# Two attention layers, each followed by a routed mixture-of-experts layer

A Trainium2 kernel in raw Bass, and a series of changes to it. Each change is traced through the code, then its result is given.

Five engine queues run one hand-synchronised program, ordered by counting semaphores. The tensor engine writes products to PSUM (`bank[...]`, `wide`), the vector and scalar engines evacuate them, GPSIMD computes powers and scatters rows by indirect DMA, and the sync queue loads tiles. As the first attention's sums finish, `residual_a(u)` adds each 512-column sum in `wide` to `xres`, and then a routing pass over `NG` = 4 groups runs `means`, `spread`, `norm`, `choose`, `count` and `place` on the vector engine against `turn_v`, `affinity` and `rank` on the tensor engine. Rows are then sorted by expert, run through `ffn(0)` and written to `x_dram`, from which `xres` is reloaded. The second attention is a software pipeline of 32 steps with the second routing pass interleaved, and `ffn(1)` ends the kernel.

## The inputs

The reference program's inputs, by name, type and shape:

~~~text
L0_attn_a_x: float32 [8, 256, 128]
L0_attn_a_Wq: float32 [128, 128]
L0_attn_a_bq: float32 [128]
L0_attn_a_Wk: float32 [128, 128]
L0_attn_a_bk: float32 [128]
L0_attn_a_Wv: float32 [128, 128]
L0_attn_a_bv: float32 [128]
L0_attn_a_Wo: float32 [128, 128]
L0_attn_a_bo: float32 [128]
L0_attn_b_W_K: float32 [16, 64, 128]
L0_attn_b_W_Q: float32 [16, 64, 128]
L0_attn_b_W_V: float32 [16, 64, 128]
L0_attn_b_W_O: float32 [128, 1024]
L0_ffn_centroids: float32 [8, 128]
L0_ffn_ln_g: float32 [8, 128]
L0_ffn_ln_b: float32 [8, 128]
L0_ffn_w1: float32 [8, 512, 128]
L0_ffn_b1: float32 [8, 512]
L0_ffn_w2: float32 [8, 128, 512]
L0_ffn_b2: float32 [8, 128]
~~~

## The kernel

This version passes the check below. Parts that the changes do not touch are left out, as marked.

~~~python
from contextlib import ExitStack
import concourse.bass as bass
from concourse import mybir
F32 = mybir.dt.float32
BF16 = mybir.dt.bfloat16
I32 = mybir.dt.int32
ALU = mybir.AluOpType
ACT = mybir.ActivationFunctionType
AX = mybir.AxisListType
P = 128
NB = 8
L = 256
T = L // P
NT = NB * T
D = 128
EPS = 1e-5
HA = 16
DHA = D // HA
OFFS = ((64, 32, 16, 8, 4, 2, 1, 0), (128, 64, 32, 16, 8, 4, 2, 1, 0))
ISCALE_A = float(DHA) ** -0.5
NU = NT // 4
UL = 4 * P
W_A = P + L
SLOTS = 10
CHUNK = 2 * NB * P
PRODS = 3
PAIRED = (((0, 0), (2, 0), (4, 0), (6, 0)), ((1, 0), (3, 0), (5, 0), (7, 0), (0, 1)))
ROUNDS = NB // 2
NR = T * ROUNDS
RP = 3
HB = 16
DHB = 64
NPAIR = HB // 2
STEPS = NPAIR // 2
RING = 4
BLOCKS = 3
MASKED = -1e30
NE = 8
F = 512
FC = F // P
NTOK = NB * L
NSLOT = (NTOK + NE * (P - 1)) // P
NDYN = NSLOT - NE
JMAX = NTOK // P - 1
GT = 4
NG = NT // GT
ROW = 2 * D + 2
WP = F + FC + 2
XR, WR, YR = 8, 4, 4
XS_AT = WR * WP + XR * ROW + 2 * F
SKIP = 4096.0
C_ID, C_BEFORE, C_CAUSAL, C_FIRST, C_UPTO = 0, 128, 256, 384, 392
C_SLOT = C_UPTO + NE * NE
C_NEXT = C_SLOT + NDYN
C_FULL = C_NEXT + NDYN
C_TOKEN = C_FULL + JMAX
C_PART = C_TOKEN + NT
C_REGION = C_PART + 1
C_COLS = C_REGION + GT * NE
def constants():
# ... lines 61 to 75 left out
    c[:, C_REGION:C_REGION + GT * NE] = np.tile(NTOK * e, GT)
# ... lines 77 to 87 left out
def view(tile, offset, dims, rows=P):
    step = tile[:].ap[0][0]
    return bass.AP(tile, offset, [[step, rows]] + [list(d) for d in dims])
# ... lines 91 to 93 left out
    def turn(self, b):
        assert self.n in (0, self.per)
        self.base, self.n = b * self.per, 0
# ... lines 97 to 104 left out
def hybrid_layer(nc, x_in, w_a, wo_a, b_a, bo_a, w_b, wo_b, cent, w1, w2, b2, sel_in, const, out):
    ctx = ExitStack()
    with ctx:
        def sb(name, shape, dt=F32):
            return ctx.enter_context(nc.sbuf_tensor(name, shape, dt))
        def sem(name):
            return ctx.enter_context(nc.semaphore(name))
        def sems(prefix, names):
            return [sem(prefix + n) for n in names.split()]
        ps = ctx.enter_context(nc.psum_tensor("ps", [P, 8 * 512], F32))
# ... lines 115 to 193 left out
        xs_dram = nc.dram_tensor("sorted_in", (NE * NTOK, ROW), F32, kind="Internal").ap()
        x_dram = nc.dram_tensor("after_ffn", (NTOK, D), F32, kind="Internal").ap()
# ... lines 196 to 225 left out
        def landed(k, s, ring, total=NSLOT):
            return 16 * (k * ((total - 1 - s % ring) // ring + 1) + s // ring)
# ... lines 228 to 239 left out
        def at(b, j):
            return (b + j // STEPS, j % STEPS)
        def nth(n):
            return n[0] * STEPS + n[1]
        def ok(n):
            return not isinstance(n[0], int) or 0 <= n[0] < NB
        def all_steps(step, lead, tail):
            for i in range(-lead, NB * STEPS + tail):
                step(*at(0, i))
        def group_at(n):
            return divmod(nth(n) - 2 * STEPS - 1, 2 * STEPS)
# ... lines 251 to 258 left out
        def least(b, n):
            return b if not isinstance(b, int) else min(b, n)
        def batch_at(place):
            return place % ROUNDS * 2 + place // ROUNDS
        def score_at(t, s):
# ... lines 264 to 273 left out
        def _(sp):
            xv = x_in.rearrange("b (t p) d -> t p b d", p=P)
            xr = xres[:].rearrange("p (n d) -> p n d", d=D)
            def load_x(i):
                sp.dma_start(xr[:, 4 * i:4 * i + 4, :], xv[i // 2][:, i % 2 * 4:i % 2 * 4 + 4, :]).then_inc(in_x[i], 16)
            load_x(0)
            sp.dma_start(cst[:], const).then_inc(in_c, 16)
            load_x(1)
            sp.dma_start(wa[:], w_a).then_inc(in_a, 16)
            sp.dma_start(ba[:], b_a).then_inc(in_a, 16)
            load_x(2)
            load_x(3)
            sp.dma_start(bo_r[:], bo_a).then_inc(in_a, 16)
            sp.dma_start(sel[:], sel_in).then_inc(in_a, 16)
            sp.dma_start(woa[:], wo_a).then_inc(in_a, 16)
            for dst, src in ((cent_s, cent), (wps, w1), (w2s, w2)):
                sp.dma_start(dst[:], src).then_inc(in_f, 16)
            sp.dma_start(b2s[:], bass.AP(b2.tensor, 0, [[0, P], [1, NE * D]])).then_inc(in_f, 16)
            for dst, src in ((wb, w_b), (wob, wo_b)):
                sp.dma_start(dst[:], src).then_inc(in_b, 16)
            sp.wait_ge(zeroed, 1)
            sp.dma_start(xs_dram.rearrange("(p n r) d -> p n (r d)", p=P, r=8),
                         view(zero, 0, [[0, NE * NTOK // P // 8], [1, 8 * ROW]])).then_inc(filled, 16)
            def slots(k):
                def load(s):
                    need(sp, f_ys, k * NSLOT + max(s - XR + 1, 0))
                    src = xs_dram[s * NTOK:s * NTOK + P, :] if s < NE else xs_dram[bass.ds(at_r[s - NE], P), :]
                    sp.dma_start(xs[s % XR][:], src).then_inc(f_ld[s % XR], 16)
                def load_w(d):
                    need(sp, f_y, k * NSLOT + (NE + d - WR + 1 if d >= WR else 0))
                    sp.dma_start(wring[d % WR][:], w1[:, bass.ds(at_w[d], WP)]).then_inc(f_wl[d % WR], 16)
                sp.wait_ge(f_sent, (k + 1) * NT * 16)
                for s in range(NE):
                    load(s)
                sp.wait_ge(f_tab, k + 1)
                at_r = loaded(first_r, mybir.EngineType.SP, NE * NTOK - P)
                at_w = loaded(own_wp, mybir.EngineType.SP, (NE - 1) * WP)
                for d in range(WR):
                    load_w(d)
                for s in range(NE, NSLOT):
                    load(s)
                    if s - NE >= WR + 3:
                        load_w(s - NE - 3)
                for d in range(NDYN - 3, NDYN):
                    load_w(d)
            slots(0)
            wait_all(sp, f_st, 0, NSLOT)
            bv = x_dram.rearrange("(b t p) d -> t p b d", p=P, t=T)
            for i in (0, 2, 1, 3):
                sp.dma_start(xr[:, 4 * i:4 * i + 4, :], bv[i // 2][:, i % 2 * 4:i % 2 * 4 + 4, :]).then_inc(in_x[i], 16)
            slots(1)
            wait_all(sp, f_st, 1, NSLOT)
        @block.gpsimd
        def _(pool):
            nc.gpsimd.memset(mhalf[:], -0.5)
            nc.gpsimd.memset(view(kT, 0, [[W_A, NB], [1, P]]), 0.0)
            nc.gpsimd.memset(view(vT, 0, [[W_A, NB], [1, P]]), 0.0)
            nc.gpsimd.memset(zero[:], 0.0)
            nc.gpsimd.memset(ones_bf[:], 1.0).then_inc(zeroed, 1)
            pool.wait_ge(zeroed, 1)
            for u in range(NU):
                pool.wait_ge(a_ve, u + 1)
                nc.gpsimd.tensor_tensor(rstd[:, 4 * u:4 * u + 4], veps[:, 4 * u:4 * u + 4], mhalf[:, 0:4],
                                        ALU.pow).then_inc(a_rs, 1)
            own = Own(pool, own_sum, 1)
            def add_up(r):
                own.turn(r)
                pool.wait_ge(a_pv, 3 * r + 2)
                need(pool, a_sum, r)
                o = r % RP * 2 * SLOTS * P
                own.after(nc.gpsimd.tensor_tensor(view(sum4, 0, [[4 * P, 2], [1, 4 * P]]),
                                                  view(pv, o, [[SLOTS * P, 2], [1, 4 * P]]),
                                                  view(pv, o + 4 * P, [[SLOTS * P, 2], [1, 4 * P]]), ALU.add))
                need(pool, a_y, r - RP + 1)
                nc.gpsimd.tensor_tensor(view(sum2, r % RP * 4 * P, [[2 * P, 2], [1, 2 * P]]),
                                        view(sum4, 0, [[4 * P, 2], [1, 2 * P]]),
                                        view(sum4, 2 * P, [[4 * P, 2], [1, 2 * P]]), ALU.add).then_inc(a_sum, 1)
            for r in range(NR):
                add_up(r)
            def powers(k, g):
                pool.wait_ge(f_ve, k * NG + g + 1)
                c = 2 * g * GT
                nc.gpsimd.tensor_tensor(rr[:, c:c + 2 * GT], vv[:, c:c + 2 * GT], mhalf[:, 0:2 * GT],
                                        ALU.pow).then_inc(f_rs, 1)
            def dispatch(k, g, tiles=range(GT)):
                n = k * NG + g + 1
                pool.wait_ge(f_row, n)
                pool.wait_ge(f_vh, n)
                pool.wait_ge(f_res, n)
                pool.wait_ge(f_al, n)
                for i in tiles:
                    t = g * GT + i
                    nc.gpsimd.indirect_dma_start(
                        out=xs_dram, out_offset=bass.IndirectOffsetOnAxis(ap=row[:, t:t + 1], axis=0),
                        in_=pack[:, t * ROW:(t + 1) * ROW], in_offset=None).then_inc(f_sent, 16)
            def give_back(k, s, place):
                q = s % YR
                pool.wait_ge(f_ys, k * NSLOT + s + 1)
                nc.gpsimd.indirect_dma_start(
                    out=place, out_offset=bass.IndirectOffsetOnAxis(ap=dest[q][:, 0:1], axis=0),
                    in_=ys[q][:], in_offset=None, bounds_check=NTOK - 1, oob_is_err=False).then_inc(f_st[q], 16)
            pool.wait_ge(filled, 16)
            for g in range(NG):
                powers(0, g)
            for g in range(NG):
                dispatch(0, g)
            for s in range(NSLOT):
                give_back(0, s, x_dram)
            for q in range(2):
                pool.wait_ge(n_ve, q + 1)
                nc.gpsimd.tensor_tensor(view(rstd, 4 * q, [[NB, T], [1, 4]]), view(veps, 4 * q, [[NB, T], [1, 4]]),
                                        view(mhalf, 0, [[4, T], [1, 4]]), ALU.pow).then_inc(n_rs, 1)
            def divide(b, j):
                n = (b, j)
                for x in range(2):
                    pool.wait_ge(b_r, 2 * nth(n) + x + 1)
                    for t in range(T):
                        px = view(pb, p_at(n, x, 0, t), [[BLOCKS * P, 2], [1, (t + 1) * P]])
                        last = nc.gpsimd.tensor_tensor(
                            px, px, view(prec, m_at(n, x) + t * 2, [[1, 2], [0, (t + 1) * P]]), ALU.mult)
                    last.then_inc(b_n, 1)
            def step(b, j):
                n = (b, j)
                divide(b, j)
                h, d = group_at(n)
                if 0 <= h < NG - 1 and d == 2:
                    powers(1, h)
                if 0 <= h < NG - 1 and d == 7:
                    dispatch(1, h, [0])
                if 1 <= h and d < GT - 1:
                    dispatch(1, h - 1, [d + 1])
            for i in range(XR):
                pool.wait_ge(f_ld[i], landed(1, i, XR))
            all_steps(step, 0, 0)
            dispatch(1, NG - 2)
            powers(1, NG - 1)
            dispatch(1, NG - 1)
            for s in range(NSLOT):
                give_back(1, s, out.rearrange("b l d -> (b l) d"))
        @block.scalar
        def _(act):
            def turned(u):
                act.wait_ge(a_xT, u + 1)
                need(act, a_proj, 3 * (u - 1))
                nc.scalar.copy(xnT[:, u % 2 * UL:(u % 2 + 1) * UL], bank[0]).then_inc(a_xTs, 1)
# ... lines 419 to 426 left out
            def sum_values():
                act.wait_ge(a_qkv, 3 * NU)
                for b in range(NB):
                    v = vT[:, window(0, b, 0):window(0, b, 0) + L]
                    last = nc.scalar.activation(v, v, ACT.Identity, accum_out=vsum[:, b:b + 1])
# ... lines 432 to 440 left out
            nc.scalar.copy(region[:], cst[0:1, C_REGION:C_REGION + GT * NE])
            nc.scalar.copy(causal[:], cst[:, C_CAUSAL:C_CAUSAL + P]).then_inc(in_r, 1)
            turned(0)
            act.wait_ge(in_a, 5 * 16)
# ... lines 445 to 452 left out
            for t in range(T):
                exps_a(t)
            def residual(k, g):
                n = k * NG + g + 1
                act.wait_ge(f_cf, n)
                for t in range(g * GT, (g + 1) * GT):
                    x = place_of(k, t) * D
                    last = nc.scalar.activation(pack[:, t * ROW + D:t * ROW + 2 * D], xres[:, x:x + D],
                                                ACT.Identity, bias=shift[:, t:t + 1], scale=plus[:, t:t + 1])
                last.then_inc(f_res, 1)
            def turned_v(k, g):
                n = k * NG + g
                act.wait_ge(f_vT, n + 1)
                need(act, f_aff, n)
                nc.scalar.copy(vTt[:], bank[k][:]).then_inc(f_vTs, 1)
            def exps(k, g):
                act.wait_ge(f_am, k * NG + g + 1)
                nc.scalar.activation(ea[:, g * GT:(g + 1) * GT], arg[:, g * GT:(g + 1) * GT],
                                     ACT.Exp).then_inc(f_ea, 1)
            def ffn(k):
                def normed(s):
                    m = k * NSLOT + s
                    tile, c = w1_of(s)
                    act.wait_ge(f_tx, m + 1)
                    need(act, f_h, m - 1)
                    if s >= NE:
                        act.wait_ge(f_wl[(s - NE) % WR], landed(k, s - NE, WR, NDYN) + 16)
                    nc.scalar.activation(xsT[s % 2][:], turned_ps[s % 2][:, 0:P], ACT.Identity,
                                         bias=tile[:, c + F + FC + 1:c + F + FC + 2],
                                         scale=tile[:, c + F + FC:c + F + FC + 1]).then_inc(f_xs, 1)
                def hidden(s):
                    m = k * NSLOT + s
                    tile, b = w1_of(s)
                    act.wait_ge(f_h, m + 1)
                    need(act, f_y, m - 1)
                    for c in (0, 1):
                        last = nc.scalar.activation(hT[s % 2][:, c * P:(c + 1) * P],
                                                    hid_act[s % 2][:, c * P:(c + 1) * P], ACT.Relu,
                                                    bias=tile[:, b + F + c:b + F + c + 1])
                    last.then_inc(f_ha, 1)
                normed(0)
                normed(1)
                for s in range(NSLOT):
                    hidden(s)
                    if s + 2 < NSLOT:
                        normed(s + 2)
            for g in range(NG + 1):
                if g < NG:
                    residual(0, g)
                    turned_v(0, g)
                if g > 0:
                    exps(0, g - 1)
            act.wait_ge(in_f, 4 * 16)
            ffn(0)
            def exp_b(n, x):
                act.wait_ge(b_mx, 2 * nth(n) + x + 1)
                for hh in range(2):
                    for t in range(T):
                        o, m = p_at(n, x, hh, t), m_at(n, x) + t * 2 + hh
                        c = (2 * x + hh) * 512 + t * P
                        last = nc.scalar.activation(pb[:, o:o + (t + 1) * P], wide[:, c:c + (t + 1) * P], ACT.Exp,
                                                    bias=nmax[:, m:m + 1], accum_out=psum[:, m:m + 1])
                last.then_inc(b_e, 1)
            def copy_p(n, x, hh):
                act.wait_ge(b_t, 4 * nth(n) + 2 * x + 2 - hh)
                need(act, b_pv, nth(n))
                c = (2 * x + hh) * BLOCKS * P
                nc.scalar.copy(pT[:, c:c + BLOCKS * P], bank[hh][:, 0:BLOCKS * P]).then_inc(b_pa, 1)
            def step(b, j):
# ... lines 522 to 526 left out
                    exp_b(n1, 0)
                if ok(n):
                    copy_p(n, 1, 1)
                if ok(n1):
                    exp_b(n1, 1)
                h, d = group_at(n)
                if 0 <= h < NG - 1 and d == 3:
                    turned_v(1, h)
                    residual(1, h)
                if 0 <= h < NG - 1 and d == 5:
                    exps(1, h)
            act.wait_ge(f_sent, NT * 16)
            all_steps(step, 1, 0)
            residual(1, NG - 1)
            turned_v(1, NG - 1)
            exps(1, NG - 1)
            ffn(1)
        @block.tensor
        def _(pe):
# ... lines 546 to 552 left out
            def project(u):
                pe.wait_ge(a_xTs, u + 1)
                for i, dst in enumerate((bank[1], bank[2], jb)):
                    need(pe, a_qkv, 3 * (u - 1) + i + 1)
                    nc.tensor.matmul(dst, wa[:, i * D:(i + 1) * D], xnT[:, u % 2 * UL:(u % 2 + 1) * UL], start=True,
# ... lines 558 to 579 left out
            def expand(i):
# ... lines 581 to 593 left out
                last.then_inc(a_ex, 1)
            def out_a(r):
                t, k = r // ROUNDS, r % ROUNDS
                pe.wait_ge(a_sum, r + 1)
                pe.wait_ge(a_pv, 3 * r + 3)
                if k % 2 == 0:
                    need(pe, a_x, r // 2 - 1)
                    nc.tensor.matmul(wide[:, o_bank(r):o_bank(r) + 512], view(cst, C_ID, [[0, P]], rows=1),
                                     view(bo_r, 0, [[0, 4], [1, D]], rows=1), start=True, stop=False,
                                     skip_group_check=True)
                for j in range(2):
                    o = o_bank(r) + (2 * k + j) % 4 * P
                    q = (r % RP * 2 + j) * 2 * P
                    slots = [sum2[:, q + s * P:q + (s + 1) * P] for s in range(2)]
                    for s in range(8, rest(t) + 1):
                        c = (r % RP * 2 + j) * SLOTS * P + s * P
                        slots.append(pv[:, c:c + P])
                    for i, slot in enumerate(slots):
                        last = nc.tensor.matmul(wide[:, o:o + P], slot, woa[:],
                                                start=False, stop=i == len(slots) - 1,
                                                skip_group_check=True)
                last.then_inc(a_y, 1)
# ... lines 616 to 618 left out
            pe.wait_ge(in_a, 5 * 16)
            for u in range(NU):
                project(u)
                if u + 2 < NU:
                    turn_xn(u + 2)
            for c in range(len(PAIRED[0])):
                score(0, c)
            for c in range(len(PAIRED[1])):
# ... lines 627 to 630 left out
                score(1, c)
            pe.wait_ge(a_qkv, 3 * NU)
            for i in range(3 * NR):
                expand(i)
                if i >= 8 and i % 3 == 2:
                    out_a((i - 8) // 3)
                if i == 8:
                    total(1)
            out_a(NR - 2)
            out_a(NR - 1)
            def turn_v(k, g):
                pe.wait_ge(f_vh, k * NG + g + 1)
                need(pe, f_vTs, k * NG + g)
                for i in range(GT):
                    t = g * GT + i
                    last = nc.tensor.transpose(bank[k][:, i * P:(i + 1) * P], pack[:, t * ROW:t * ROW + D], ident)
                last.then_inc(f_vT, 1)
            def affinity(k, g):
                pe.wait_ge(f_vTs, k * NG + g + 1)
                for i in range(GT):
                    c = aff_at[k][g] + i * NE
                    last = nc.tensor.matmul(wide[:, c:c + NE], vTt[:, i * P:(i + 1) * P], cent_s[:], start=True, stop=True)
                last.then_inc(f_aff, 1)
            def rank(k, g):
                pe.wait_ge(f_oh, k * NG + g + 1)
                need(pe, f_hs, k * NG + g)
                need(pe, f_row, k * NG + g - 1)
                c = g * GT * NE
                to, at = wide, rank_at[k][g]
                nc.tensor.matmul(to[:, at:at + GT * NE], before[:], onehot[:, c:c + GT * NE], start=True,
                                 stop=False, skip_group_check=True)
                for i in range(GT - 1):
                    nc.tensor.matmul(view(to, at + (i + 1) * NE, [[NE, GT - 1 - i], [1, NE]]), ones_bf[:],
                                     view(onehot, c + i * NE, [[0, GT - 1 - i], [1, NE]]), start=False, stop=False,
                                     skip_group_check=True)
                for h in range(g):
                    nc.tensor.matmul(view(to, at, [[NE, GT], [1, NE]]), ones_bf[:],
                                     view(hsum, h * NE, [[0, GT], [1, NE]]), start=False, stop=False,
                                     skip_group_check=True)
                nc.tensor.matmul(to[:, at:at + GT * NE], ones_bf[0:1, :], region[:], start=False, stop=True,
                                 skip_group_check=True).then_inc(f_rank, 1)
            def totals(k):
                pe.wait_ge(f_hs, (k + 1) * NG)
                for h in range(NG):
                    last = nc.tensor.matmul(wide[:, total_at:total_at + NE], ones_bf[:],
                                            hsum[:, h * NE:(h + 1) * NE], start=h == 0, stop=h == NG - 1)
                last.then_inc(f_total, 1)
            def ffn(k):
# ... lines 679 to 695 left out
                def output(s):
                    m = k * NSLOT + s
                    pe.wait_ge(f_ha, m + 1)
                    pe.wait_ge(f_hv, m + 1)
                    need(pe, f_ys, m - 1)
                    for c in range(FC):
                        w = w2s[:, s * F + c * D:s * F + (c + 1) * D] if s < NE else \
                            w2s[:, bass.ds(at_e[s - NE] + c * D, D)]
                        last = nc.tensor.matmul(wide[:, s % 2 * 512:s % 2 * 512 + D], hT[s % 2][:, c * P:(c + 1) * P], w,
                                                start=c == 0, stop=c == FC - 1)
                    last.then_inc(f_y, 1)
# ... lines 707 to 709 left out
                    hidden(s)
                    if s + 2 < NSLOT:
                        turn_x(s + 2)
                    if s > 0:
                        if s - 1 == NE - 2:
                            pe.wait_ge(f_tab, k + 1)
                            at_e = loaded(own_w2, mybir.EngineType.PE, (NE - 1) * F)
                        output(s - 1)
                output(NSLOT - 1)
            pe.wait_ge(a_x, NU)
            pe.wait_ge(in_r, 1)
            pe.wait_ge(in_f, 4 * 16)
            for g in range(NG + 1):
                if g < NG:
                    turn_v(0, g)
                    affinity(0, g)
                if g > 0:
                    rank(0, g - 1)
            totals(0)
            ffn(0)
            def turn_xb(b):
                pe.wait_ge(b_xn, b + 1)
                need(pe, b_pa, 3 * STEPS * b - 6)
                for t in range(T):
                    last = nc.tensor.transpose(bank[1][:, t * P:(t + 1) * P], xn[:, t * D:(t + 1) * D], ident)
                last.then_inc(b_xT, 1)
            def project_qk(n, x):
                need(pe, b_qk, 2 * nth(n) + x)
                if n[1] == 0:
                    pe.wait_ge(b_xTs, n[0] + 1)
# ... lines 740 to 743 left out
            def project_v(n, b, i):
                need(pe, b_z, nth(n))
                need(pe, b_v, nth(n) + 2)
                c = 2 * HB * DHB + i // 2 * 512
                nc.tensor.matmul(bank[2][:], xnT[:, i % 2 * P:(i % 2 + 1) * P], wb[:, c:c + 512], start=True,
                                 stop=True).then_inc(b_vp, 1)
            def out_proj_b(n):
                need(pe, b_z, nth(n))
                if ok(n):
                    pe.wait_ge(b_pd, nth(n) + 1)
                for t in range(T):
                    for p in range(NPAIR):
# ... lines 756 to 758 left out
            def scores_b(n, x):
                pe.wait_ge(b_qk, 2 * nth(n) + x + 1)
                need(pe, b_e, 2 * nth(n) + x - 1)
                r = (n[1] % 2 * 2 + x) * 2 * L
# ... lines 763 to 775 left out
            def turn_p(n, x):
                pe.wait_ge(b_n, 2 * nth(n) + x + 1)
                for hh in (1, 0):
                    if x == 1:
                        pe.wait_ge(b_pa, 3 * nth(n) + 2 - hh)
                    elif hh == 1:
                        need(pe, b_pa, 3 * nth(n))
# ... lines 783 to 800 left out
            def values_b(n):
                pe.wait_ge(b_pa, 3 * nth(n) + 3)
                pe.wait_ge(b_pd, nth(n) + 1)
                pe.wait_ge(b_v, least(nth(n) + 3, NB * STEPS))
                need(pe, b_z, nth(n))
                for x in range(2):
# ... lines 807 to 814 left out
            def step(b, j):
# ... lines 816 to 834 left out
                if 0 <= h < NG - 1 and d == 3:
                    pe.wait_ge(b_pa, 3 * nth(n) + 3)
                    turn_v(1, h)
                if 0 <= h < NG - 1 and d == 4:
                    pe.wait_ge(b_pd, nth(n) + 1)
                    affinity(1, h)
                if 0 <= h < NG - 1 and d == 6:
                    pe.wait_ge(b_pd, nth(n) + 1)
                    rank(1, h)
                if j == 1 and some(b + 1):
# ... lines 845 to 858 left out
        def _(dve):
            def xtile(b, t):
                return xres[:, bass.ds((t * NB + b) * D, D)]
            def statistics(tiles, cols, done):
                for t in tiles:
                    last = nc.vector.bn_stats(stat[:, t * 6:(t + 1) * 6], xres[:, t * D:(t + 1) * D])
# ... lines 865 to 898 left out
            def less_max(t):
# ... lines 900 to 904 left out
                nc.vector.tensor_tensor(view(ex, t * SLOTS * P, [[P, n], [1, P]]),
                                        view(wide, score_at(t, 0), [[P, n], [1, P]]),
                                        view(smax, t * P, [[0, n], [1, P]]), ALU.subtract).then_inc(a_lm, 1)
            def differences(t):
                n, e = rest(t), t * SLOTS * P
                dve.wait_ge(a_e, t + 1)
                all_e = view(ex, e, [[P, n], [1, P]])
                nc.vector.tensor_tensor(all_e, all_e, view(ex, e + n * P, [[0, n], [1, P]]),
                                        ALU.subtract).then_inc(a_df, 1)
            def weights(t):
                n, e = rest(t), t * SLOTS * P
                dve.wait_ge(a_z, t + 1)
                e0 = ex[:, e + n * P:e + (n + 1) * P]
                smo.after(nc.vector.scalar_tensor_tensor(zall[:], e0, float(L), wide[:, t * 512:t * 512 + P], ALU.mult,
                                                         ALU.add))
                smo.after(nc.vector.reciprocal(zinv[:], zall[:]))
                w = view(ex, e, [[P, n + 1], [1, P]])
                nc.vector.tensor_tensor(w, w, view(zinv, 0, [[0, n + 1], [1, P]]), ALU.mult).then_inc(a_w, 1)
            def weigh_values(i):
                r, c = i // 3, i % 3
                t, k = r // ROUNDS, r % ROUNDS
# ... lines 926 to 941 left out
                last.then_inc(a_pv, 1)
            def residual_a(u):
                r = 2 * u + 1
                dve.wait_ge(a_y, r + 1)
                xu = xres[:, u * UL:(u + 1) * UL]
                nc.vector.tensor_tensor(xu, xu, wide[:, o_bank(r):o_bank(r) + UL], ALU.add).then_inc(a_x, 1)
            def quarter(u):
                dve.wait_ge(in_x[u], 16)
                statistics(range(4 * u, 4 * u + 4), [[1, 4]], a_ve)
            quarter(0)
            for u in range(NU):
                if u + 1 < NU:
                    quarter(u + 1)
                norm_a(u)
# ... lines 956 to 959 left out
            less_max(0)
            products(1, 2)
            differences(0)
            products(1, 3)
            products(1, 4)
            weights(0)
            less_max(1)
            dve.wait_ge(a_qkv, 3 * NU)
            dve.wait_ge(a_vs, 1)
            for r in range(NR):
                for c in range(3):
                    weigh_values(3 * r + c)
                if r == 1:
                    differences(1)
                if r == 2:
                    weights(1)
                if r in (3, 5, 7):
                    residual_a((r - 3) // 2)
            residual_a(NU - 1)
            fo = Own(dve, own_f, 1000)
            fo.turn(0)
            def experts_of(tile, lo, n):
                return tile[:, lo * NE:(lo + n) * NE].rearrange("p (t e) -> p t e", e=NE)
            def means(k, g):
                lo = g * GT
                for t in range(lo, lo + GT):
                    x = place_of(k, t) * D
                    last = nc.vector.bn_stats(stat[:, t * 6:(t + 1) * 6], xres[:, x:x + D])
                fo.after(last)
                for t in range(lo, lo + GT):
                    last = nc.vector.bn_aggr(fmv[:, t * 2:(t + 1) * 2], stat[:, t * 6:(t + 1) * 6])
                fo.after(last)
            def spread(g):
                lo = g * GT
                var = view(fmv, 2 * lo + 1, [[2, GT]])
                one, two = vv[:, 2 * lo:2 * lo + GT], vv[:, 2 * lo + GT:2 * lo + 2 * GT]
                fo.after(nc.vector.tensor_scalar(one, var, EPS, None, ALU.add))
                fo.after(nc.vector.reciprocal(rv[:, lo:lo + GT], one))
                fo.after(nc.vector.tensor_tensor(var2[:, lo:lo + GT], var, rv[:, lo:lo + GT], ALU.mult))
                nc.vector.tensor_scalar(two, var2[:, lo:lo + GT], EPS, None, ALU.add).then_inc(f_ve, 1)
            def norm(k, g):
                lo = g * GT
                own = slice(lo, lo + GT)
                r1, r2 = rr[:, 2 * lo:2 * lo + GT], rr[:, 2 * lo + GT:2 * lo + 2 * GT]
                dve.wait_ge(f_rs, k * NG + g + 1)
                nc.vector.tensor_tensor(both[:, own], r1, r2, ALU.mult)
                nc.vector.tensor_scalar(plus[:, own], r1, 1.0, None, ALU.add)
                fo.after(nc.vector.scalar_tensor_tensor(shift[:, own], view(fmv, 2 * lo, [[2, GT]]), -1.0, r1,
                                                        ALU.mult, ALU.mult))
                nc.vector.tensor_tensor(root2[:, own], vv[:, 2 * lo + GT:2 * lo + 2 * GT], r2,
                                        ALU.mult).then_inc(f_cf, 1)
                for t in range(lo, lo + GT):
                    x = place_of(k, t) * D
                    last = nc.vector.tensor_scalar(pack[:, t * ROW:t * ROW + D], xres[:, x:x + D],
                                                   fmv[:, 2 * t:2 * t + 1], both[:, t:t + 1], ALU.subtract, ALU.mult)
                last.then_inc(f_vh, 1)
            def choose(k, g):
                lo = g * GT
                own = slice(lo, lo + GT)
                dve.wait_ge(f_aff, k * NG + g + 1)
                aff = view(wide, aff_at[k][g], [[NE, GT], [1, NE]])
                fo.after(nc.vector.tensor_reduce(amax[:, own], aff, AX.X, ALU.max))
                fo.after(nc.vector.tensor_tensor(experts_of(pick, lo, GT), aff, view(amax, lo, [[1, GT], [0, NE]]),
                                                 ALU.is_equal))
                fo.after(nc.vector.tensor_tensor(experts_of(pick2, lo, GT), experts_of(pick, lo, GT),
                                                 view(cst, C_FIRST, [[0, GT], [1, NE]]), ALU.mult))
                fo.after(nc.vector.tensor_reduce(pmax[:, own], experts_of(pick2, lo, GT), AX.X, ALU.max))
                nc.vector.tensor_tensor(experts_of(onehot, lo, GT), experts_of(pick2, lo, GT),
                                        view(pmax, lo, [[1, GT], [0, NE]]), ALU.is_equal).then_inc(f_oh, 1)
            def count(k, g):
                lo = g * GT
                own = slice(lo, lo + GT)
                dve.wait_ge(f_oh, k * NG + g + 1)
                with nc.allow_low_precision(reason="counts of at most GT, exact in bfloat16"):
                    nc.vector.tensor_reduce(hsum[:, g * NE:(g + 1) * NE], view(onehot, lo * NE, [[1, NE], [NE, GT]]),
                                            AX.X, ALU.add).then_inc(f_hs, 1)
                fo.after(nc.vector.scalar_tensor_tensor(arg[:, own], amax[:, own], -1.0, root2[:, own],
                                                        ALU.mult, ALU.mult))
                nc.vector.tensor_scalar(arg[:, own], arg[:, own], 80.0, None, ALU.min).then_inc(f_am, 1)
            def place(k, g):
                lo = g * GT
                own = slice(lo, lo + GT)
                dve.wait_ge(f_rank, k * NG + g + 1)
                fo.after(nc.vector.tensor_tensor(experts_of(pick, lo, GT), view(wide, rank_at[k][g], [[NE, GT], [1, NE]]),
                                                 experts_of(onehot, lo, GT), ALU.mult))
                fo.after(nc.vector.tensor_reduce(row_f[:, own], experts_of(pick, lo, GT), AX.X, ALU.add))
                nc.vector.tensor_copy(row[:, own], row_f[:, own]).then_inc(f_row, 1)
                dve.wait_ge(f_ea, k * NG + g + 1)
                fo.after(nc.vector.tensor_scalar(pmax[:, own], ea[:, own], 1.0, None, ALU.add))
                nc.vector.reciprocal(view(pack, lo * ROW + 2 * D, [[ROW, GT]]), pmax[:, own]).then_inc(f_al, 1)
            def tables(k):
                dve.wait_ge(f_total, k + 1)
# ... lines 1052 to 1106 left out
                def finish(s):
                    dve.wait_ge(f_y, k * NSLOT + s + 1)
                    t = xs[s % XR]
                    nc.vector.scalar_tensor_tensor(ys[s % YR][:], wide[:, s % 2 * 512:s % 2 * 512 + D],
                                                   t[:, 2 * D:2 * D + 1], t[:, D:2 * D], ALU.mult,
                                                   ALU.add).then_inc(f_ys, 1)
                for s in range(NSLOT):
                    if s == NE:
                        at_e = loaded(own_w2, mybir.EngineType.DVE, (NE - 1) * F)
                    before_y(s)
                    hidden(s)
                    if s > 0:
                        finish(s - 1)
                finish(NSLOT - 1)
            dve.wait_ge(a_x, NU)
            nc.vector.tensor_copy(view(pack, 2 * D + 1, [[ROW, NT]]), cst[:, C_TOKEN:C_TOKEN + NT])
            for g in range(2):
                means(0, g)
                spread(g)
            for g in range(NG + 2):
                if g < NG:
                    norm(0, g)
                if g + 2 < NG:
                    means(0, g + 2)
                    spread(g + 2)
                if 0 <= g - 1 < NG:
                    choose(0, g - 1)
                    count(0, g - 1)
                if 0 <= g - 2:
                    place(0, g - 2)
            tables(0)
            ffn(0)
            dve.wait_ge(in_b, 2 * 16)
            nc.vector.tensor_scalar(wb[:, 0:HB * DHB], wb[:, 0:HB * DHB], float(DHB) ** -0.5, None,
                                    ALU.mult).then_inc(b_w, 1)
            def norm_b(b):
                need(dve, b_xT, b)
                for t in range(T):
                    last = nc.vector.tensor_scalar(xn[:, t * D:(t + 1) * D], xtile(b, t),
                                                   mv[:, bass.ds((t * NB + b) * 2, 1)],
                                                   rstd[:, bass.ds(t * NB + b, 1)], ALU.subtract, ALU.mult)
                last.then_inc(b_xn, 1)
            def copy_v(n, i):
                dve.wait_ge(b_vp, nth(n) + 3)
                c = (i % 2 * HB + i // 2 * 8) * DHB
                nc.vector.tensor_copy(vb[:, c:c + 8 * DHB], bank[2][:]).then_inc(b_v, 1)
            def copy_xT(b):
                dve.wait_ge(b_xT, b + 1)
                nc.vector.tensor_copy(xnT[:, 0:L], bank[1][:, 0:L]).then_inc(b_xTs, 1)
            def copy_qk(n, x):
                r = (n[1] % 2 * 2 + x) * 2 * L
                dve.wait_ge(b_j, 2 * nth(n) + x + 1)
                nc.vector.tensor_copy(qk[:, r:r + 2 * L], jb).then_inc(b_qk, 1)
            def copy_z(n):
                dve.wait_ge(b_pv, nth(n) + 1)
                c = 2 * n[1] * L
                nc.vector.tensor_copy(zT[:, c:c + 2 * L], bank[2][:]).then_inc(b_z, 1)
            def copy_p(n):
                dve.wait_ge(b_t, 4 * nth(n) + 4)
                nc.vector.tensor_copy(pT[:, 2 * BLOCKS * P:3 * BLOCKS * P], bank[0][:, 0:BLOCKS * P]).then_inc(b_pd, 1)
            def max_b(n, x):
                dve.wait_ge(b_s, 2 * nth(n) + x + 1)
                for t in range(T):
                    m = m_at(n, x) + t * 2
# ... lines 1171 to 1174 left out
            def invert(n, x):
                dve.wait_ge(b_e, 2 * nth(n) + x + 1)
                m = m_at(n, x)
                nc.vector.reciprocal(prec[:, m:m + 2 * T], psum[:, m:m + 2 * T]).then_inc(b_r, 1)
# ... lines 1179 to 1182 left out
            def step(b, j):
# ... lines 1184 to 1192 left out
                if ok(n2):
                    copy_qk(n2, 0)
                if some(bv) and j != 1 or some(b) and j == 1:
                    copy_v(n, (j + 2) % STEPS)
                if ok(n):
                    copy_p(n)
                if ok(n1):
                    invert(n1, 0)
                if j == 1 and some(b + 1):
                    copy_xT(b + 1)
                if ok(n2):
                    copy_qk(n2, 1)
                if j == 0 and some(b - 1):
                    residual_b(b - 1)
                if j == 0 and some(b) and some(b + 1):
                    norm_b(b + 1)
                h, d = group_at(n)
                if 0 <= h < NG - 1:
                    if d == 0:
                        dve.wait_ge(b_x, 2 * h + 2)
                        means(1, h)
                    if d == 1:
                        spread(h)
                    if d == 2:
                        norm(1, h)
                    if d == 4:
                        choose(1, h)
                    if d == 5:
                        count(1, h)
                    if d == 6:
                        place(1, h)
            for q in range(2):
                dve.wait_ge(in_x[q], 32)
                dve.wait_ge(in_x[q + 2], 32)
                statistics([t * NB + 4 * q + i for t in range(T) for i in range(4)], [[NB, T], [1, 4]], n_ve)
                if q == 0:
                    dve.wait_ge(n_rs, 1)
                    norm_b(0)
            dve.wait_ge(n_rs, 2)
            dve.wait_ge(f_sent, NT * 16)
            nc.vector.tensor_copy(view(pack, 2 * D + 1, [[GT * ROW, NG], [2 * ROW, T], [ROW, 2]]),
                                  view(cst, C_TOKEN, [[2, NG], [NB, T], [1, 2]]))
            all_steps(step, 3, 1)
            dve.wait_ge(b_x, NB)
            means(1, NG - 1)
            spread(NG - 1)
            norm(1, NG - 1)
            choose(1, NG - 1)
            count(1, NG - 1)
            place(1, NG - 1)
            tables(1)
            ffn(1)
def kernel(**inputs):
    import numpy as np
    import concourse.bacc as bacc
    from concourse.bass_utils import run_bass_kernel_spmd as run
# ... lines 1249 to 1267 left out
    for name, v in laid.items():
        v = np.ascontiguousarray(v)
        arrays["in_" + name] = v
        args.append(nc.dram_tensor("in_" + name, v.shape, mybir.dt.from_np(v.dtype), kind="ExternalInput").ap())
    args.append(nc.dram_tensor("out_0", (NB, L, D), F32, kind="ExternalOutput").ap())
# ... lines 1273 to 1275 left out
~~~

## The check

Each version is built for the chip and then run in the instruction-level simulator with its race detector on. The run must end, and the outputs must be finite and agree with the reference within bounds. A version can fail by a data race (a PSUM bank conflict among them), a semaphore race, a deadlock, NaN or inf, wrong values, a read of memory that it has not written, or a refusal by the build. The simulator fills memory that was never written with NaN and refuses most reads of bytes that still belong to an earlier tile.

## Change 1, to the kernel above

~~~diff
--- before.py
+++ after.py
@@ -32,6 +32,7 @@
 DHB = 64
 NPAIR = HB // 2
 STEPS = NPAIR // 2
+RELOAD = ((0, 1), (1, 4), (4, 6), (6, 8))
 RING = 4
 BLOCKS = 3
 MASKED = -1e30
@@ -319,8 +320,9 @@
             slots(0)
             wait_all(sp, f_st, 0, NSLOT)
             bv = x_dram.rearrange("(b t p) d -> t p b d", p=P, t=T)
-            for i in (0, 2, 1, 3):
-                sp.dma_start(xr[:, 4 * i:4 * i + 4, :], bv[i // 2][:, i % 2 * 4:i % 2 * 4 + 4, :]).then_inc(in_x[i], 16)
+            for i, (lo, hi) in enumerate(RELOAD):
+                for t in range(T):
+                    sp.dma_start(xr[:, t * NB + lo:t * NB + hi, :], bv[t][:, lo:hi, :]).then_inc(in_x[i], 16)
             slots(1)
             wait_all(sp, f_st, 1, NSLOT)
         @block.gpsimd
@@ -379,10 +381,11 @@
                 dispatch(0, g)
             for s in range(NSLOT):
                 give_back(0, s, x_dram)
-            for q in range(2):
+            def powers_b(q):
+                lo, n = RELOAD[q][0], RELOAD[q][1] - RELOAD[q][0]
                 pool.wait_ge(n_ve, q + 1)
-                nc.gpsimd.tensor_tensor(view(rstd, 4 * q, [[NB, T], [1, 4]]), view(veps, 4 * q, [[NB, T], [1, 4]]),
-                                        view(mhalf, 0, [[4, T], [1, 4]]), ALU.pow).then_inc(n_rs, 1)
+                nc.gpsimd.tensor_tensor(view(rstd, lo, [[NB, T], [1, n]]), view(veps, lo, [[NB, T], [1, n]]),
+                                        view(mhalf, 0, [[n, T], [1, n]]), ALU.pow).then_inc(n_rs, 1)
             def divide(b, j):
                 n = (b, j)
                 for x in range(2):
@@ -395,6 +398,8 @@
             def step(b, j):
                 n = (b, j)
                 divide(b, j)
+                if n in ((0, 1), (0, 2)):
+                    powers_b(j + 1)
                 h, d = group_at(n)
                 if 0 <= h < NG - 1 and d == 2:
                     powers(1, h)
@@ -404,6 +409,8 @@
                     dispatch(1, h - 1, [d + 1])
             for i in range(XR):
                 pool.wait_ge(f_ld[i], landed(1, i, XR))
+            powers_b(0)
+            powers_b(1)
             all_steps(step, 0, 0)
             dispatch(1, NG - 2)
             powers(1, NG - 1)
@@ -722,9 +729,10 @@
             for g in range(NG + 1):
                 if g < NG:
                     turn_v(0, g)
-                    affinity(0, g)
                 if g > 0:
                     rank(0, g - 1)
+                if g < NG:
+                    affinity(0, g)
             totals(0)
             ffn(0)
             def turn_xb(b):
@@ -975,7 +983,6 @@
                     weights(1)
                 if r in (3, 5, 7):
                     residual_a((r - 3) // 2)
-            residual_a(NU - 1)
             fo = Own(dve, own_f, 1000)
             fo.turn(0)
             def experts_of(tile, lo, n):
@@ -1118,29 +1125,45 @@
                     if s > 0:
                         finish(s - 1)
                 finish(NSLOT - 1)
-            dve.wait_ge(a_x, NU)
             nc.vector.tensor_copy(view(pack, 2 * D + 1, [[ROW, NT]]), cst[:, C_TOKEN:C_TOKEN + NT])
+            dve.wait_ge(a_x, NU - 1)
             for g in range(2):
                 means(0, g)
                 spread(g)
-            for g in range(NG + 2):
-                if g < NG:
-                    norm(0, g)
-                if g + 2 < NG:
-                    means(0, g + 2)
-                    spread(g + 2)
-                if 0 <= g - 1 < NG:
-                    choose(0, g - 1)
-                    count(0, g - 1)
-                if 0 <= g - 2:
-                    place(0, g - 2)
+            residual_a(NU - 1)
+            norm(0, 0)
+            means(0, 2)
+            spread(2)
+            norm(0, 1)
+            choose(0, 0)
+            count(0, 0)
+            dve.wait_ge(a_x, NU)
+            means(0, 3)
+            spread(3)
+            place(0, 0)
+            norm(0, 2)
+            choose(0, 1)
+            count(0, 1)
+            place(0, 1)
+            norm(0, 3)
+            choose(0, 2)
+            count(0, 2)
+            place(0, 2)
+            choose(0, 3)
+            count(0, 3)
+            place(0, 3)
             tables(0)
             ffn(0)
             dve.wait_ge(in_b, 2 * 16)
             nc.vector.tensor_scalar(wb[:, 0:HB * DHB], wb[:, 0:HB * DHB], float(DHB) ** -0.5, None,
                                     ALU.mult).then_inc(b_w, 1)
+            def statistics_b(q):
+                lo, hi = RELOAD[q]
+                dve.wait_ge(in_x[q], 48)
+                statistics([t * NB + b for t in range(T) for b in range(lo, hi)], [[NB, T], [1, hi - lo]], n_ve)
             def norm_b(b):
                 need(dve, b_xT, b)
+                dve.wait_ge(n_rs, 1 if b == 0 else 2 if b < 4 else 3 if b < 6 else 4)
                 for t in range(T):
                     last = nc.vector.tensor_scalar(xn[:, t * D:(t + 1) * D], xtile(b, t),
                                                    mv[:, bass.ds((t * NB + b) * 2, 1)],
@@ -1206,6 +1229,8 @@
                     residual_b(b - 1)
                 if j == 0 and some(b) and some(b + 1):
                     norm_b(b + 1)
+                if n in ((-1, 2), (0, 0), (0, 1)):
+                    statistics_b(nth(n) + 2 if b == 0 else 1)
                 h, d = group_at(n)
                 if 0 <= h < NG - 1:
                     if d == 0:
@@ -1221,14 +1246,8 @@
                         count(1, h)
                     if d == 6:
                         place(1, h)
-            for q in range(2):
-                dve.wait_ge(in_x[q], 32)
-                dve.wait_ge(in_x[q + 2], 32)
-                statistics([t * NB + 4 * q + i for t in range(T) for i in range(4)], [[NB, T], [1, 4]], n_ve)
-                if q == 0:
-                    dve.wait_ge(n_rs, 1)
-                    norm_b(0)
-            dve.wait_ge(n_rs, 2)
+            statistics_b(0)
+            norm_b(0)
             dve.wait_ge(f_sent, NT * 16)
             nc.vector.tensor_copy(view(pack, 2 * D + 1, [[GT * ROW, NG], [2 * ROW, T], [ROW, 2]]),
                                   view(cst, C_TOKEN, [[2, NG], [NB, T], [1, 2]]))
~~~

The change splits the `xres` reload into the four `RELOAD` ranges, spreads second-layer statistics and powers over the steps, and reorders the first routing pass and `residual_a(NU - 1)`. Two things are to be checked: whether the `in_x`, `n_ve` and `n_rs` thresholds cover every `xres` and `rstd` column that `statistics_b` and `norm_b` read, and whether the new `place`, `rank` and `affinity` orders contain no circular wait.

Each `in_x[i]` holds 16 from `load_x(i)` and gains 16 from each of two reload copies. The total is 48, so `dve.wait_ge(in_x[q], 48)` passes only with both halves of `RELOAD[q]` landed, and `statistics_b(q)` reads exactly tiles `t * NB + b` of that range. It runs for q = 0, 1, 2, 3 in order. `powers_b(q)` waits for `n_ve` at q + 1 and writes the same `rstd` columns. `norm_b` waits for `n_rs` at 1, 2, 3, 4 for batches 0, 1–3, 4–5, 6–7, which are the range bounds, so every column is covered. `powers_b(2)` and `powers_b(3)` follow `divide(0, 1)` and `divide(0, 2)` on the GPSIMD queue and need statistics issued in vector steps (0, 0) and (0, 1), one step earlier, so they hold nothing up.

For g = 1 to 3 the vector queue holds `norm(0, g)` ahead of `choose`, `count` and `place` of g - 1. `turn_v(0, g)` needs that norm's `f_vh`, and `rank(0, g - 1)` needs that choose's `f_oh`. `exps(0, g - 1)` follows `residual(0, g)` and `turned_v(0, g)`, fed by the same norm. `affinity(0, g)` then feeds `choose(0, g)`. `spread(3)` precedes `place(0, 0)`, and `residual_a(3)` waits for `a_y` at 8, reached at `out_a(7)`, which is issued before the tensor wait on `a_x`. The wait for `a_x` at `NU - 1` covers the three units that `means(0, 0)` to `means(0, 2)` read, and the wait for `NU` stands ahead of `means(0, 3)`. The chain never turns back.

Verdict: it passes the check.

Result: the version passed the check.

## Change 2, to the kernel above

~~~diff
--- before.py
+++ after.py
@@ -716,15 +716,22 @@
                             at_e = loaded(own_w2, mybir.EngineType.PE, (NE - 1) * F)
                         output(s - 1)
                 output(NSLOT - 1)
-            pe.wait_ge(a_x, NU)
+            turn_v(0, 0)
+            out_a(NR - 1)
             pe.wait_ge(in_r, 1)
             pe.wait_ge(in_f, 4 * 16)
-            for g in range(NG + 1):
-                if g < NG:
-                    turn_v(0, g)
-                    affinity(0, g)
-                if g > 0:
-                    rank(0, g - 1)
+            affinity(0, 0)
+            turn_v(0, 1)
+            rank(0, 0)
+            affinity(0, 1)
+            turn_v(0, 2)
+            rank(0, 1)
+            affinity(0, 2)
+            rank(0, 2)
+            turn_v(0, 3)
+            affinity(0, 3)
+            rank(0, 3)
+            pe.wait_ge(a_x, NU)
             totals(0)
             ffn(0)
             def turn_xb(b):
~~~

The change inserts `turn_v(0, 0)` and `out_a(NR - 1)` ahead of an unrolled first routing pass on the tensor engine, and moves its `a_x` wait to just before `totals(0)`. Two things are to be checked: whether writes to `bank[0]` and `wide` stay ordered against `residual_a(NU - 1)` without the earlier wait, and whether each product of `out_a(NR - 1)` enters `wide` exactly once.

`turn_v(0, 0)` opens with `pe.wait_ge(f_vh, k * NG + g + 1)`, a wait for 1. `norm(0, 0)` raises it, and the vector queue holds `residual_a(NU - 1)` and then `dve.wait_ge(a_x, NU)` ahead of that norm. `f_vh` at 1 therefore implies `a_x` at 4. The new `bank[0]` and `wide` writes all stand behind this wait, so they follow the residual's read.

The lines after the `expand` loop still call `out_a(NR - 1)`, so its products enter `wide` twice. With r = 7, k is 3, and both calls add with `start=False`. `residual_a(3)` waits for `a_y` at 8, the first call's count, and reads one copy. The second call finds `a_sum` 8 and `a_pv` 24 already reached and adds after that read. The later groups in `affinity`, `rank`, `totals` and `output` open with `start=True`, which overwrites, as the Trainium skill's PSUM page states.

The unrolled order also runs through: `norm(0, g)` precedes `choose(0, g - 1)` on the vector queue, so `turn_v(0, 1)` and `turn_v(0, 2)` may stand ahead of `rank(0, 0)` and `rank(0, 1)`. `rank(0, 2)`, ahead of `turn_v(0, 3)`, needs `f_oh` 3, `f_hs` 2 and `f_row` 1, which the vector queue raises before any wait that needs that turn.

Verdict: it passes the check.

Result: the version passed the check.

## Change 3, on top of change 1

~~~diff
--- before.py
+++ after.py
@@ -983,6 +983,7 @@
                     weights(1)
                 if r in (3, 5, 7):
                     residual_a((r - 3) // 2)
+            residual_a(NU - 1)
             fo = Own(dve, own_f, 1000)
             fo.turn(0)
             def experts_of(tile, lo, n):
@@ -1125,8 +1126,8 @@
                     if s > 0:
                         finish(s - 1)
                 finish(NSLOT - 1)
+            dve.wait_ge(a_x, NU)
             nc.vector.tensor_copy(view(pack, 2 * D + 1, [[ROW, NT]]), cst[:, C_TOKEN:C_TOKEN + NT])
-            dve.wait_ge(a_x, NU - 1)
             for g in range(2):
                 means(0, g)
                 spread(g)
~~~

The change adds a `residual_a(NU - 1)` call after the attention loop and replaces the vector engine's `NU - 1` wait on `a_x` with a wait for `NU` before the token copy. Two things are to be checked: whether the last unit of `xres` receives its `wide` sum exactly once, and whether `a_x` at `NU` follows the vector engine's last read of that sum.

`residual_a(u)` adds `wide[:, o_bank(r):o_bank(r) + UL]` into `xu` in place, with r = 2u + 1. The attention loop calls it for u = 0, 1, 2 at r = 3, 5, 7. The version it starts from calls `residual_a(NU - 1)` between the first two `spread` calls and `norm(0, 0)`. The diff keeps that call and adds another after the loop, so u = 3 runs twice. Both wait for `a_y` at 8, which stays reached, so the second call is not held.

The added call takes `a_x` to 4 and the older one takes it to 5, so `NU` comes before the last read. The tensor wait on `a_x` then passes, but `turn_v(0, 0)` behind it needs `f_vh` 1 from `norm(0, 0)`, which stands behind the second call. `wide` is therefore still the same finished sum when it is read again.

Tiles 12–15, the second 128 tokens of batches 4–7, become x plus twice the attention output, bias included. `means(0, 3)`, `norm(0, 3)` and `residual(0, 3)` carry that into routing and the experts, so the output is wrong.

Verdict: it gives wrong values.

Result: the version gave wrong values.

~~~text
output 0 (8, 256, 128): relative error 9.837e-02 (under 2e-2 is asked for); farthest at (5, 252, 4): -0.858303964138031 for 6.51121187210083
~~~
